# A change to a kernel

A Trainium2 kernel in Tile for eight cores. Each change is traced through the code before it is run; then its result is given, and at the end why.

## The inputs

From the reference program:

~~~python
kernel_name = 'mk_adaln_d1_jaxref_r8_3ce4e8'
_drawn_inputs = setup_float32
def setup_float32(seed: int=0):
    np.random.seed(seed)
    _w = jnp.asarray
    def _L0_attn_setup():
        import jax, jax.numpy as jnp
        import numpy as np
        B, S, D = (4, 256, 128)
        H = 16
        HD = D // H
        key = jax.random.key(0)
        ks = jax.random.split(key, 5)
        x = jax.random.normal(ks[0], (B, S, D), dtype=jnp.float32)
        w_qkv = jax.random.normal(ks[1], (3 * D, D), dtype=jnp.float32) * (1.0 / np.sqrt(D))
        b_qkv = jax.random.normal(ks[2], (3 * D,), dtype=jnp.float32) * 0.01
        w_out = jax.random.normal(ks[3], (D, D), dtype=jnp.float32) * (1.0 / np.sqrt(D))
        b_out = jax.random.normal(ks[4], (D,), dtype=jnp.float32) * 0.01
        return {'x': x, 'w_qkv': w_qkv, 'b_qkv': b_qkv, 'w_out': w_out, 'b_out': b_out}
    _L0_attn_in = _L0_attn_setup()
    def _L0_ffn_setup():
        import jax, jax.numpy as jnp
        import numpy as np
        import math
        DMODEL = 128
        DFF = 512
        NUM_EXPERTS = 8
        TOPK = 2
        CAP_FACTOR = 1.25
        EPS = 1.1920929e-07
        def _trunc_normal(key, shape, fan_in, scale=1.0):
            std = scale * (1.0 / fan_in) ** 0.5
            return jax.random.truncated_normal(key, -2.0, 2.0, shape, jnp.float32) * std
        key = jax.random.key(0)
        ks = jax.random.split(key, 5)
        return {'x': jax.random.normal(ks[0], (2, 256, DMODEL), jnp.float32), 'router_weight': _trunc_normal(ks[1], (NUM_EXPERTS, DMODEL), DMODEL), 'ff_pre_act_weight': _trunc_normal(ks[2], (NUM_EXPERTS, DFF, DMODEL), DMODEL), 'gate_weight': _trunc_normal(ks[3], (NUM_EXPERTS, DFF, DMODEL), DMODEL), 'ff_post_act_weight': _trunc_normal(ks[4], (NUM_EXPERTS, DMODEL, DFF), DFF)}
    _L0_ffn_in = _L0_ffn_setup()
    _L0_c = _w((lambda *s: np.random.randn(*s).astype(np.float32) * 0.05)(4, 128))
    _L0_wmod = _w((lambda *s: np.random.randn(*s).astype(np.float32) * 0.05)(128, 6 * 128) * 128 ** (-0.5))
    _d = {'L0_attn_x': _L0_attn_in['x'], 'L0_attn_w_qkv': _L0_attn_in['w_qkv'], 'L0_attn_b_qkv': _L0_attn_in['b_qkv'], 'L0_attn_w_out': _L0_attn_in['w_out'], 'L0_attn_b_out': _L0_attn_in['b_out'], 'L0_ffn_router_weight': _L0_ffn_in['router_weight'], 'L0_ffn_ff_pre_act_weight': _L0_ffn_in['ff_pre_act_weight'], 'L0_ffn_gate_weight': _L0_ffn_in['gate_weight'], 'L0_ffn_ff_post_act_weight': _L0_ffn_in['ff_post_act_weight'], 'L0_c': _L0_c, 'L0_wmod': _L0_wmod}
    _x0 = _d['L0_attn_x']
    _d['L0_attn_x'] = jax.random.normal(jax.random.fold_in(jax.random.key(0), 1), (4, 1024, 128), dtype=_x0.dtype)
    del _x0
    return _d
def setup_float32(seed=0):
    import zlib
    import numpy as np
    out = dict(_drawn_inputs(seed))
    spreads = {}
    factors = {'L0_attn_b_qkv': 8.0, 'L0_attn_b_out': 8.0}
    for name, (base, spread) in spreads.items():
        noise = np.random.default_rng([zlib.crc32(name.encode()), seed]).standard_normal(out[name].shape)
        drawn = base * np.exp(spread * noise) if base else spread * noise
        out[name] = jnp.asarray(drawn.astype(out[name].dtype))
    for name, factor in factors.items():
        out[name] = (out[name] * factor).astype(out[name].dtype)
    return out
def setup_inputs():
    return {k: jnp.asarray(v).astype(jnp.bfloat16) for k, v in setup_float32(0).items()}
~~~

## The kernel

This version passes the check below.

~~~python
import contextlib
import numpy as np
import ml_dtypes
import concourse.bass as bass
import concourse.tile as tile
from concourse import mybir
from concourse.kernels.custom_comms.mesh import tile_mesh_allgather_device
F32 = mybir.dt.float32
BF = mybir.dt.bfloat16
ALU = mybir.AluOpType
ACTF = mybir.ActivationFunctionType
AX = mybir.AxisListType
GROUPS = [list(range(8))]
ALLC = ("core_a", "core_b", "hbm")
NEG = -1.0e30
CAP = 64
def input_shard_spec():
    return {
        "L0_attn_x": (("core_a", "core_b"), None, None),
        "L0_c": (("core_a", "core_b"), None),
        "L0_ffn_ff_pre_act_weight": (ALLC, None, None),
        "L0_ffn_gate_weight": (ALLC, None, None),
        "L0_ffn_ff_post_act_weight": (ALLC, None, None),
    }
def _consts():
    ident = np.eye(128, dtype=np.float32)
    tri = np.triu(np.ones((128, 128), np.float32), 1)
    iota = np.tile(np.arange(1, CAP + 1, dtype=np.float32)[None, :], (128, 1))
    ones = np.ones((128, 128), np.float32)
    shared = np.concatenate([ident, tri, iota, ones], axis=1)
    per = []
    for p in (0, 1):
        k = np.arange(128)[:, None]
        q = np.arange(64)[None, :]
        m = np.where(k < 64, (k <= q), p == 1).astype(np.float32)
        perm = np.roll(np.eye(128, dtype=np.float32), 64 * p, axis=1)
        per.append(np.concatenate([perm, m, m], axis=1))
    hm = np.zeros((128, 16, 128), np.float32)
    for h in range(16):
        hm[8 * h : 8 * h + 8, h, :] = 1.0
    return (
        shared.astype(ml_dtypes.bfloat16),
        np.stack(per).astype(ml_dtypes.bfloat16),
        hm.reshape(128, 2048).astype(ml_dtypes.bfloat16),
    )
def kernel(tc, ins, outs):
    nc = tc.nc
    x_d = ins["L0_attn_x"]
    wqkv_d, bqkv_d = ins["L0_attn_w_qkv"], ins["L0_attn_b_qkv"]
    wo_d, bo_d = ins["L0_attn_w_out"], ins["L0_attn_b_out"]
    rw_d = ins["L0_ffn_router_weight"]
    wpre_d, wgate_d, wpost_d = (
        ins["L0_ffn_ff_pre_act_weight"],
        ins["L0_ffn_gate_weight"],
        ins["L0_ffn_ff_post_act_weight"],
    )
    c_d, wmod_d = ins["L0_c"], ins["L0_wmod"]
    out_d = outs[0]
    shared_np, per_np, hm_np = _consts()
    cs_d = nc.inline_tensor(shared_np, name="cshared")
    cm_d = nc.inline_tensor(per_np, name="cper")
    ch_d = nc.inline_tensor(hm_np, name="chm")
    with (
        contextlib.ExitStack() as stack,
        tc.tile_pool(name="const", bufs=1) as cp,
        tc.tile_pool(name="work", bufs=2) as wp,
        tc.tile_pool(name="small", bufs=3) as sp,
        tc.tile_pool(name="pp", bufs=3) as ppool,
        tc.tile_pool(name="psS", bufs=3, space=bass.MemoryType.PSUM) as psS,
        tc.tile_pool(name="psY", bufs=1, space=bass.MemoryType.PSUM) as psY,
        tc.tile_pool(name="psM", bufs=1, space=bass.MemoryType.PSUM) as psM,
    ):
        xt = cp.tile([128, 8, 128], BF, name="xt")
        xn = x_d[0].rearrange("(j t) d -> t j d", t=128)
        nc.sync.dma_start(out=xt[:, 0:2], in_=xn[:, 0:2])
        cc_ = cp.tile([128, 1], BF, name="ccol")
        nc.scalar.dma_start(out=cc_[:], in_=c_d.rearrange("a p -> p a"))
        wmod = cp.tile([128, 768], BF, name="wmod")
        nc.scalar.dma_start(out=wmod[:], in_=wmod_d[:, :])
        cs = cp.tile([128, 448], BF, name="cs")
        nc.gpsimd.dma_start(out=cs[:], in_=cs_d[:, :])
        ident, tri, iota1, ones = cs[:, 0:128], cs[:, 128:256], cs[:, 256:320], cs[:, 320:448]
        wq_n = cp.tile([128, 3, 128], BF, name="wq_n")
        nc.scalar.dma_start(out=wq_n[:], in_=wqkv_d.rearrange("(k o) d -> o k d", k=3))
        bq = cp.tile([128, 4], BF, name="bq")
        nc.gpsimd.dma_start(out=bq[:, 0:3], in_=bqkv_d.rearrange("(k o) -> o k", k=3))
        par = nc.sync.partition_id() % 2
        cper = cp.tile([128, 256], BF, name="cper")
        nc.sync.dma_start(out=cper[:], in_=cm_d[bass.ds(par, 1)].squeeze(0))
        perm, mk128 = cper[:, 0:128], cper[:, 128:256]
        nc.sync.dma_start(out=xt[:, 2:8], in_=xn[:, 2:8])
        hm = cp.tile([128, 16, 128], BF, name="hm")
        nc.sync.dma_start(out=hm[:].rearrange("p a b -> p (a b)"), in_=ch_d[:, :])
        we_n = cp.tile([128, 3, 512], BF, name="we_n")
        nc.sync.dma_start(
            out=we_n[:, 0].rearrange("p (c d) -> p c d", c=4),
            in_=wgate_d[0].rearrange("(c f) d -> f c d", c=4),
        )
        nc.sync.dma_start(
            out=we_n[:, 1].rearrange("p (c d) -> p c d", c=4),
            in_=wpre_d[0].rearrange("(c f) d -> f c d", c=4),
        )
        nc.sync.dma_start(out=we_n[:, 2], in_=wpost_d[0])
        xv2 = x_d[0].rearrange("(m s h i) d -> s h i m d", s=2, h=2, i=64)
        xo = cp.tile([128, 4, 128], BF, name="xo")
        nc.sync.dma_start(out=xo[0:64], in_=xv2[1][bass.ds(par, 1)].squeeze(0))
        nc.sync.dma_start(out=xo[64:128], in_=xv2[0][bass.ds(par, 1)].squeeze(0))
        wo_n = cp.tile([128, 128], BF, name="wo_n")
        nc.sync.dma_start(out=wo_n[:], in_=wo_d[:, :])
        rw_n = cp.tile([8, 128], BF, name="rw_n")
        nc.sync.dma_start(out=rw_n[:], in_=rw_d[:, :])
        nc.sync.dma_start(out=bq[:, 3:4], in_=bo_d.rearrange("(o k) -> o k", k=1))
        half = cp.tile([128, 1], F32, name="half")
        nc.vector.memset(half[:], -0.5)
        mhalf = half[:]
        dum = cp.tile([128, 1], F32, name="dum")
        nc.vector.memset(dum[:], 0.0)
        nc.scalar.activation(dum[:], dum[:], ACTF.Exp)
        V = cp.tile([128, 8, 16, 9], BF, name="V")
        nc.gpsimd.memset(V[:, :, :, 8:9], 1.0)
        st = cp.tile([128, 8, 6], F32, name="st1")
        mv = cp.tile([128, 8, 2], F32, name="mv1")
        rstd = cp.tile([128, 8], F32, name="rstd1")
        ve = cp.tile([128, 8], F32, name="ve1")
        xh = cp.tile([128, 8, 128], BF, name="xh")
        hT = cp.tile([128, 8, 128], BF, name="hT")
        QT = cp.tile([128, 512], BF, name="QT")
        KT = cp.tile([128, 1024], BF, name="KT")
        Qb = cp.tile([128, 4, 16, 128], BF, name="Qb")
        wT = cp.tile([128, 3, 128], BF, name="wT")
        mod = cp.tile([128, 8], F32, name="mod")
        oc = cp.tile([128, 2], F32, name="oc")
        qb = cp.tile([128, 2], F32, name="qb")
        def ln_stats(a, b):
            for j in range(a, b):
                nc.vector.bn_stats(st[:, j], xt[:, j])
                nc.vector.bn_aggr(mv[:, j], st[:, j])
            nc.vector.tensor_scalar(ve[:, a:b], mv[:, a:b, 1], 1e-5, None, ALU.add)
            nc.gpsimd.tensor_tensor(rstd[:, a:b], ve[:, a:b], mhalf.to_broadcast([128, b - a]), ALU.pow)
        def ln_xh(a, b):
            for j in range(a, b):
                nc.vector.tensor_scalar(xh[:, j], xt[:, j], mv[:, j, 0:1], rstd[:, j : j + 1], ALU.subtract, ALU.mult)
        def perm_mm(tp, a, b):
            for j in range(a, b):
                nc.tensor.matmul(tp[:, (j - a) * 128 : (j - a + 1) * 128], lhsT=xh[:, j], rhs=perm, start=True, stop=True, skip_group_check=True)
        def q_mm(ps, i):
            nc.tensor.matmul(ps[:, 0:64], lhsT=wT[:, 0], rhs=hT[:, 2 * i + 1, 0:64], start=True, stop=True, skip_group_check=True)
            nc.tensor.matmul(ps[:, 64:128], lhsT=wT[:, 0], rhs=hT[:, 2 * i, 0:64], start=True, stop=True, skip_group_check=True)
        def qb_mul(eng, i, a, b):
            eng.tensor_tensor(Qb[:, i, a:b], QT[:, i * 128 : (i + 1) * 128].unsqueeze(1).to_broadcast([128, b - a, 128]), hm[:, a:b], ALU.mult)
        def v_evac(eng, ps, a, b):
            o, n = V[:, a:b, :, 0:8], ps.rearrange("p (j h e) -> p j h e", j=b - a, h=16)
            if eng is nc.scalar:
                eng.activation(o, n, ACTF.Copy)
            else:
                eng.tensor_copy(o, n)
        th = sp.tile([128, 1], F32, name="cth")
        nc.scalar.activation(th[:], cc_[:], ACTF.Tanh, scale=0.5)
        th2 = sp.tile([128, 1], F32, name="cth2")
        nc.vector.tensor_scalar(th2[:], th[:], 0.5, 0.5, ALU.mult, ALU.add)
        sc = sp.tile([128, 1], BF, name="csil")
        nc.vector.tensor_tensor(sc[:], th2[:], cc_[:], ALU.mult)
        modp = psM.tile([128, 512], F32, name="m", tag="m")
        for k in range(6):
            nc.tensor.matmul(modp[:, k : k + 1], lhsT=wmod[:, k * 128 : (k + 1) * 128], rhs=sc[:], start=(k == 0), stop=True, skip_group_check=True)
        ln_stats(0, 2)
        nc.scalar.activation(mod[:, 0:6], modp[:, 0:6], ACTF.Copy)
        nc.vector.tensor_scalar(oc[:], mod[:, 1:5:3], 1.0, None, ALU.add)
        tpw = psS.tile([128, 2048], BF, name="tpw", tag="S")
        for k in range(3):
            nc.tensor.transpose(tpw[:, k * 128 : (k + 1) * 128], wq_n[:, k, :], ident)
        nc.scalar.activation(wT[:].rearrange("p a b -> p (a b)"), tpw[:, 0:384], ACTF.Copy)
        nc.gpsimd.tensor_scalar(qb[:, 0:1], bq[:, 0:1], 8.0 ** -0.5, None, ALU.mult)
        nc.gpsimd.tensor_copy(qb[:, 1:2], bq[:, 1:2])
        ln_xh(0, 2)
        ps0 = psS.tile([128, 1024], F32, name="ps0", tag="S")
        ps1 = psS.tile([128, 1024], F32, name="ps1", tag="S")
        perm_mm(ps0, 0, 2)
        nc.scalar.activation(hT[:, 0:2].rearrange("p a b -> p (a b)"), ps0[:, 0:256], ACTF.Identity, bias=mod[:, 0:1], scale=oc[:, 0:1])
        q_mm(ps1[:, 0:128], 0)
        nc.tensor.matmul(ps1[:, 512:768], lhsT=wT[:, 1], rhs=hT[:, 0:2].rearrange("p a b -> p (a b)"), start=True, stop=True, skip_group_check=True)
        for j in range(2):
            nc.tensor.matmul(ps0[:, 512 + j * 128 : 640 + j * 128], lhsT=hT[:, j], rhs=wT[:, 2], start=True, stop=True, skip_group_check=True)
        nc.scalar.activation(QT[:, 0:128], ps1[:, 0:128], ACTF.Identity, bias=qb[:, 0:1], scale=8.0 ** -0.5)
        nc.vector.tensor_scalar(KT[:, 0:256], ps1[:, 512:768], qb[:, 1:2], None, ALU.add)
        for z in range(4):
            qb_mul(nc.vector, 0, 4 * z, 4 * z + 4)
        v_evac(nc.scalar, ps0[:, 512:768], 0, 2)
        Pd = [cp.tile([128, 2, 512], BF, name=f"Pd{n}") for n in range(3)]
        P0 = [cp.tile([128, 2, 512], BF, name=f"P0{n}") for n in range(2)]
        for t in P0:
            nc.gpsimd.memset(t[:, :, 192:256], 0.0)
        for t in P0 + Pd:
            nc.gpsimd.memset(t[:, :, 448:512], 0.0)
        woT = cp.tile([128, 136], BF, name="woT")
        rwT = woT[:, 128:136]
        dgs = cp.tile([128, 128], BF, name="dgs")
        gbb = cp.tile([128, 128], F32, name="gbb")
        gg = cp.tile([128, 2], F32, name="gg")
        wmine = cp.tile([128, 1536], BF, name="wmine")
        wall = cp.tile([128, 8, 1536], BF, name="wall")
        def prep(a, b, tiles, dve_hT, qeng):
            n = b - a
            ln_stats(a, b)
            yield
            ln_xh(a, b)
            ps = psS.tile([128, 1024], F32, name="psx", tag="S")
            perm_mm(ps, a, b)
            yield
            o = hT[:, a:b].rearrange("p a b -> p (a b)")
            if dve_hT:
                nc.vector.tensor_scalar(o, ps[:, 0 : n * 128], oc[:, 0:1], mod[:, 0:1], ALU.mult, ALU.add)
            else:
                nc.scalar.activation(o, ps[:, 0 : n * 128], ACTF.Identity, bias=mod[:, 0:1], scale=oc[:, 0:1])
            yield
            ps2 = psS.tile([128, 1024], F32, name="psk", tag="S")
            for t, i in enumerate(tiles):
                q_mm(ps2[:, t * 128 : t * 128 + 128], i)
            nc.tensor.matmul(ps2[:, 512 : 512 + n * 128], lhsT=wT[:, 1], rhs=o, start=True, stop=True, skip_group_check=True)
            for j in range(a, b):
                nc.tensor.matmul(ps[:, 512 + (j - a) * 128 : 640 + (j - a) * 128], lhsT=hT[:, j], rhs=wT[:, 2], start=True, stop=True, skip_group_check=True)
            yield
            q0 = tiles[0] * 128
            nc.scalar.activation(QT[:, q0 : q0 + len(tiles) * 128], ps2[:, 0 : len(tiles) * 128], ACTF.Identity, bias=qb[:, 0:1], scale=8.0 ** -0.5)
            nc.vector.tensor_scalar(KT[:, a * 128 : b * 128], ps2[:, 512 : 512 + n * 128], qb[:, 1:2], None, ALU.add)
            if qeng is nc.vector:
                qb_mul(qeng, tiles[0], 0, 8)
            yield
            if qeng is nc.vector:
                qb_mul(qeng, tiles[0], 8, 16)
            else:
                for i in tiles:
                    qb_mul(qeng, i, 0, 16)
            v_evac(nc.vector, ps[:, 512 : 512 + n * 128], a, b)
            yield
        def misc_setup():
            sgn = sp.tile([128, 2], F32, name="sgn")
            gv = mod[:, 2:6:3]
            nc.vector.tensor_scalar(sgn[:], gv, 0.0, 2.0, ALU.is_ge, ALU.mult)
            nc.vector.tensor_scalar(sgn[:], sgn[:], -1.0, None, ALU.add)
            nc.vector.tensor_tensor(gg[:], gv, sgn[:], ALU.mult)
            nc.vector.scalar_tensor_tensor(gg[:], gg[:], 0.25, sgn[:], ALU.max, ALU.mult)
            wo_s = cp.tile([128, 128], BF, name="wo_s")
            nc.gpsimd.tensor_scalar(wo_s[:], wo_n[:], gg[:, 0:1], None, ALU.mult)
            dg = cp.tile([128, 128], BF, name="dg")
            nc.gpsimd.tensor_scalar(dg[:], ident, gg[:, 1:2], None, ALU.mult)
            yield
            bog = sp.tile([128, 2], F32, name="bog")
            nc.gpsimd.tensor_tensor(bog[:, 0:1], bq[:, 3:4], gg[:, 0:1], ALU.mult)
            nc.gpsimd.tensor_copy(bog[:, 1:2], bq[:, 2:3])
            tp = psM.tile([128, 1024], BF, name="m", tag="m")
            nc.tensor.transpose(tp[:, 0:128], wo_s[:], ident)
            nc.tensor.transpose(tp[:, 128:136], rw_n[:], ident[0:8, 0:8])
            nc.vector.tensor_copy(woT[:], tp[:, 0:136])
            t1 = cp.tile([128, 128], F32, name="t1")
            nc.gpsimd.tensor_scalar(t1[:], ident, bog[:, 0:1], None, ALU.mult)
            yield
            t2 = cp.tile([128, 128], F32, name="t2")
            nc.gpsimd.tensor_scalar(t2[:], woT[:, 0:128], bog[:, 1:2], None, ALU.mult)
            nc.gpsimd.tensor_tensor(dgs[:], t1[:], t2[:], ALU.add)
            bcp = psM.tile([128, 512], F32, name="m", tag="m")
            nc.tensor.matmul(bcp[:, 0:128], lhsT=ones, rhs=dg[:], start=True, stop=True)
            nc.vector.tensor_copy(gbb[:], bcp[:, 0:128])
            yield
        def weights():
            for m in range(3):
                tp = psM.tile([128, 1024], BF, name="m", tag="m")
                for c in range(4):
                    nc.tensor.transpose(tp[:, c * 128 : (c + 1) * 128], we_n[:, m, c * 128 : (c + 1) * 128], ident)
                yield
                nc.vector.tensor_copy(wmine[:, m * 512 : (m + 1) * 512], tp[:, 0:512])
                yield
            cc = stack.enter_context(tc.collective(replica_groups=GROUPS, shared_outs=[wall[:]], sems=1))
            (recv,) = cc.sems
            cc.remote_dma_broadcast_einops(wall[:], wmine[:], remote_sem=recv, repeat="R p f -> S p R f")
            hold.append((cc, recv))
            yield
        hold = []
        def weights_wait():
            cc, recv = hold.pop()
            cc.wait_inc(recv, 16, acquire=[wall[:]])
            stack.close()
        mine = cp.tile([128, 4, 128], BF, name="mine")
        cnt = {"d": 0, "z": 0}
        mk = mk128.unsqueeze(1).to_broadcast([128, 2, 128])
        def tile_units(i):
            out = []
            if i == 0:
                for hh in range(4):
                    pt = P0[cnt["z"] % 2]
                    cnt["z"] += 1
                    pieces = []
                    for bk in range(2):
                        for s in range(2):
                            h = hh * 4 + bk * 2 + s
                            pieces.append((bk, s * 256, h, 0, 0, 128))
                            pieces.append((bk, s * 256 + 128, h, 1, 0, 64))
                    vw = lambda t: t[:].rearrange("p b (s c) -> p b s c", s=2)[:, :, :, 0:192]
                    ms = []
                    for bk in range(2):
                        ms.append((nc.vector, lambda t, bk=bk: t[:, bk].rearrange("p (s c) -> p s c", s=2)[:, :, 64:192], mk))
                    out.append((i, pieces, pt, vw, ms))
                return out
            if i == 1:
                segs = [([0, 1, 2, 3], 0, True)]
            elif i == 2:
                segs = [([0, 1, 2], 0, False), ([3, 4, 5], 128, True)]
            else:
                segs = [([0, 1, 2, 3], 0, False), ([4, 5, 6, 7], 0, True)]
            for hp in range(8):
                for js, off, dg_ in segs:
                    pieces = []
                    for bk in range(2):
                        h = hp * 2 + bk
                        col = off
                        for j in js:
                            w = 64 if j == 2 * i + 1 else 128
                            pieces.append((bk, col, h, j, 0, w))
                            col += w
                    if dg_:
                        pt = Pd[cnt["d"] % 3]
                        cnt["d"] += 1
                        ms = [(nc.vector, lambda t: t[:, :, 320:448], mk)]
                    else:
                        pt = None
                        ms = []
                    vw = lambda t, off=off, col=col: t[:, :, off:col]
                    out.append((i, pieces, pt, vw, ms))
            return out
        def emit_qk(u):
            i, pieces = u[0], u[1]
            S = psS.tile([128, 2, 512], F32, name="Sc", tag="S")
            for (bk, col, h, j, qo, w) in pieces:
                nc.tensor.matmul(
                    S[:, bk, col : col + w],
                    lhsT=KT[:, j * 128 : (j + 1) * 128],
                    rhs=Qb[:, i, h, qo : qo + w],
                    start=True, stop=True, skip_group_check=True,
                )
            return S
        def emit_exp(u, S):
            pt = u[2]
            if pt is None:
                pt = ppool.tile([128, 2, 512], BF, name="Pf")
            nc.scalar.activation(u[3](pt), u[3](S), ACTF.Exp)
            for (eng, sl, m_) in u[4]:
                eng.tensor_tensor(sl(pt), sl(pt), m_, ALU.mult)
            return pt
        def emit_pv(u, pt, y, first):
            for (bk, col, h, j, qo, w) in u[1]:
                nc.tensor.matmul(
                    y[:, h, :], lhsT=pt[:, bk, col : col + 128], rhs=V[:, j, h, :],
                    start=first, stop=True, skip_group_check=True,
                )
                first = False
        def post(i, y):
            rD = sp.tile([128, 16], F32, name="rD")
            nc.vector.reciprocal(rD[:], y[:, :, 8])
            yn = wp.tile([128, 16, 8], BF, name="yn")
            nc.vector.tensor_tensor(yn[:], y[:, :, 0:8], rD[:].unsqueeze(2).to_broadcast([128, 16, 8]), ALU.mult)
            yield
            tp = psM.tile([128, 1024], BF, name="m", tag="m")
            nc.tensor.transpose(tp[:, 0:128], yn[:].rearrange("p a b -> p (a b)"), ident)
            yT = wp.tile([128, 128], BF, name="yT")
            nc.vector.tensor_copy(yT[:], tp[:, 0:128])
            yield
            po = psM.tile([128, 512], F32, name="m", tag="m")
            nc.tensor.matmul(po[:, 0:128], lhsT=ones, rhs=dgs[:], start=True, stop=False)
            nc.tensor.matmul(po[:, 0:128], lhsT=yT[:], rhs=woT[:, 0:128], start=False, stop=True)
            x1 = wp.tile([128, 128], F32, name="x1")
            nc.vector.tensor_tensor(x1[:], xo[:, i], po[:, 0:128], ALU.add)
            st2 = sp.tile([128, 6], F32, name="st2")
            nc.vector.bn_stats(st2[:], x1[:])
            mv2 = sp.tile([128, 2], F32, name="mv2")
            nc.vector.bn_aggr(mv2[:], st2[:])
            rs = sp.tile([128, 1], F32, name="rs2")
            ve2 = sp.tile([128, 1], F32, name="ve2")
            nc.vector.tensor_scalar(ve2[:], mv2[:, 1:2], 1e-5, None, ALU.add)
            nc.gpsimd.tensor_tensor(rs[:], ve2[:], mhalf, ALU.pow)
            yield
            xh2 = wp.tile([128, 128], BF, name="xh2")
            nc.vector.tensor_scalar(xh2[:], x1[:], mv2[:, 0:1], rs[:], ALU.subtract, ALU.mult)
            tp = psM.tile([128, 1024], BF, name="m", tag="m")
            nc.tensor.transpose(tp[:, 0:128], xh2[:], ident)
            yield
            h2T = wp.tile([128, 128], BF, name="h2T")
            nc.vector.tensor_scalar(h2T[:], tp[:, 0:128], oc[:, 1:2], mod[:, 3:4], ALU.mult, ALU.add)
            pl = psM.tile([128, 512], F32, name="m", tag="m")
            nc.tensor.matmul(pl[:, 0:8], lhsT=h2T[:], rhs=rwT, start=True, stop=True)
            yield
            lg = sp.tile([128, 8], F32, name="lg")
            nc.vector.tensor_copy(lg[:], pl[:, 0:8])
            m8 = sp.tile([128, 8], F32, name="m8")
            nc.vector.max(m8[:], lg[:])
            M = sp.tile([128, 8], BF, name="M")
            nc.vector.tensor_scalar(M[:], lg[:], m8[:, 1:2], None, ALU.is_ge)
            nh = sp.tile([128, 1], F32, name="nh")
            nc.vector.tensor_scalar(nh[:], m8[:, 1:2], -0.5, None, ALU.mult)
            pp = psM.tile([128, 512], F32, name="m", tag="m")
            nc.tensor.matmul(pp[:, 0:8], lhsT=tri, rhs=M[:], start=True, stop=True)
            T = sp.tile([128, 1], F32, name="T")
            nc.scalar.activation(T[:], m8[:, 0:1], ACTF.Tanh, bias=nh[:], scale=0.5)
            yield
            pm = sp.tile([128, 8], BF, name="pm")
            nc.vector.scalar_tensor_tensor(pm[:], pp[:, 0:8], 1.0, M[:], ALU.add, ALU.mult)
            P = wp.tile([128, 8, CAP], BF, name="P")
            nc.vector.tensor_tensor(P[:], pm[:].unsqueeze(2).to_broadcast([128, 8, CAP]), iota1.unsqueeze(1).to_broadcast([128, 8, CAP]), ALU.is_equal)
            pg = psM.tile([128, 512], F32, name="m", tag="m")
            nc.tensor.matmul(pg[:], lhsT=xh2[:], rhs=P[:].rearrange("p a b -> p (a b)"), start=True, stop=True)
            w2 = sp.tile([128, 1], F32, name="w2")
            nc.vector.tensor_scalar(w2[:], T[:], -0.5, 0.5, ALU.mult, ALU.add)
            A = sp.tile([128, 8], F32, name="A")
            nc.vector.tensor_scalar(A[:], lg[:], m8[:, 0:1], T[:], ALU.is_equal, ALU.mult)
            W = sp.tile([128, 8], BF, name="W")
            nc.vector.scalar_tensor_tensor(W[:], A[:], w2[:], M[:], ALU.add, ALU.mult)
            yield
            hG = wp.tile([128, 8, CAP], BF, name="hG")
            nc.scalar.activation(hG[:].rearrange("p a b -> p (a b)"), pg[:], ACTF.Identity, bias=mod[:, 3:4], scale=oc[:, 1:2])
            Pw = wp.tile([128, 8, CAP], BF, name="Pw")
            nc.gpsimd.tensor_tensor(Pw[:], P[:], W[:].unsqueeze(2).to_broadcast([128, 8, CAP]), ALU.mult)
            yield
            if hold:
                weights_wait()
            acts = []
            for k in range(4):
                gp = psS.tile([128, 2, 512], F32, name="gp", tag="S")
                for m in range(2):
                    for e in range(2):
                        for c in range(4):
                            o = (c * 2 + e) * CAP
                            nc.tensor.matmul(
                                gp[:, m, o : o + CAP],
                                lhsT=wall[:, 2 * k + e, m * 512 + c * 128 : m * 512 + (c + 1) * 128],
                                rhs=hG[:, 2 * k + e], start=True, stop=True, skip_group_check=True,
                            )
                if k == 1:
                    tp = psM.tile([128, 1024], BF, name="m", tag="m")
                    for kk in range(4):
                        nc.tensor.transpose(tp[:, kk * 128 : (kk + 1) * 128], Pw[:, 2 * kk : 2 * kk + 2].rearrange("p a b -> p (a b)"), ident)
                    PT = wp.tile([128, 4, 128], BF, name="PT")
                yield
                t = wp.tile([128, 512], BF, name="tanh")
                nc.scalar.activation(t[:], gp[:, 0], ACTF.Tanh, scale=0.5)
                if k == 1:
                    nc.vector.tensor_copy(PT[:].rearrange("p a b -> p (a b)"), tp[:, 0:512])
                u = wp.tile([128, 512], BF, name="u")
                nc.vector.scalar_tensor_tensor(u[:], t[:], 1.0, gp[:, 0], ALU.add, ALU.mult)
                a = wp.tile([128, 4, 2, CAP], BF, name=f"a{k}")
                nc.vector.scalar_tensor_tensor(a[:].rearrange("p a b c -> p (a b c)"), gp[:, 1], 0.5, u[:], ALU.mult, ALU.mult)
                acts.append(a)
                yield
            pe = psM.tile([128, 4, 128], F32, name="m", tag="m")
            for k in range(4):
                for e in range(2):
                    for c in range(4):
                        nc.tensor.matmul(
                            pe[64 * e : 64 * e + 64, k], lhsT=acts[k][:, c, e],
                            rhs=wall[:, 2 * k + e, 1024 + c * 128 : 1024 + (c + 1) * 128],
                            start=(k == 0 and c == 0), stop=(c == 3), skip_group_check=True,
                        )
            yield
            eo = wp.tile([128, 4, 128], BF, name="eo")
            nc.vector.tensor_tensor(eo[:], pe[:], gbb[:].unsqueeze(1).to_broadcast([128, 4, 128]), ALU.mult)
            yield
            pf = psM.tile([128, 512], F32, name="m", tag="m")
            for k in range(4):
                nc.tensor.matmul(pf[:, 0:128], lhsT=PT[:, k], rhs=eo[:, k], start=(k == 0), stop=(k == 3))
            nc.vector.tensor_tensor(mine[:, i], x1[:], pf[:, 0:128], ALU.add)
            yield
        bg = []
        def advance(n):
            while n > 0 and bg:
                try:
                    next(bg[0])
                    n -= 1
                except StopIteration:
                    bg.pop(0)
        def drain(g):
            while g in bg:
                advance(1)
        preps = {1: prep(2, 4, [1], False, nc.vector), 2: prep(4, 8, [2, 3], True, nc.gpsimd)}
        bg += [preps[1], misc_setup(), weights(), preps[2]]
        quota = {0: 3, 1: 2, 2: 2, 3: 2}
        units = [u for i in range(4) for u in tile_units(i)]
        y, prev = None, -1
        S = emit_qk(units[0])
        for n, u in enumerate(units):
            i = u[0]
            if n + 1 < len(units):
                ni = units[n + 1][0]
                if ni != i and ni in preps:
                    drain(preps[ni])
                Sn = emit_qk(units[n + 1])
            pt = emit_exp(u, S)
            first = i != prev
            prev = i
            advance(quota[i])
            if first:
                y = psY.tile([128, 16, 9], F32, name="y")
            emit_pv(u, pt, y, first)
            if n + 1 == len(units) or units[n + 1][0] != i:
                bg.append(post(i, y))
            S = Sn
        advance(10000)
        every = cp.tile([128, 8, 512], BF, name="every")
        tile_mesh_allgather_device(tc, every[:], mine[:].rearrange("p a b -> p (a b)"), "R p f -> S p R f", replica_groups=GROUPS)
        ev = every[:].rearrange("p (b h) (m d) -> p b h m d", h=2, d=128)
        ov = out_d.rearrange("b (m s h i) d -> s b i h m d", s=2, h=2, i=64)
        for s in range(2):
            for b in range(4):
                for hh in range(2):
                    eng = nc.sync if hh else nc.scalar
                    eng.dma_start(out=ov[s, b, :, hh], in_=ev[64 * (1 - s) : 64 * (1 - s) + 64, b, hh])
~~~

## The check

Each version is built for the chip and then run in the instruction-level simulator with its race detector on. The run must end, and the outputs must be finite and agree with the reference within bounds. A version can fail by a data race, a semaphore race, a deadlock, NaN or inf, wrong values, a read of memory that it has not written, or a refusal by the build. The simulator fills memory that was never written with NaN and refuses most reads of bytes that still belong to an earlier tile. Tile gives a tile its slot at its first write; tiles of one tag take their slots in the order in which the code first writes them, while other ready work may be reordered; a deadlock over slots is found when the kernel is built.

## Change 1, to the kernel above

~~~diff
--- before.py
+++ after.py
@@ -110,6 +110,9 @@
         rw_n = cp.tile([8, 128], BF, name="rw_n")
         nc.sync.dma_start(out=rw_n[:], in_=rw_d[:, :])
         nc.sync.dma_start(out=bq[:, 3:4], in_=bo_d.rearrange("(o k) -> o k", k=1))
+        ET = mybir.EngineType
+        sched = stack.enter_context(contextlib.ExitStack())
+        sched.enter_context(tc.manual_schedule(engines={ET.PE, ET.Activation, ET.DVE, ET.Pool}))
         half = cp.tile([128, 1], F32, name="half")
         nc.vector.memset(half[:], -0.5)
         mhalf = half[:]
@@ -270,16 +273,17 @@
                 yield
                 nc.vector.tensor_copy(wmine[:, m * 512 : (m + 1) * 512], tp[:, 0:512])
                 yield
-            cc = stack.enter_context(tc.collective(replica_groups=GROUPS, shared_outs=[wall[:]], sems=1))
+            cc = cstack.enter_context(tc.collective(replica_groups=GROUPS, shared_outs=[wall[:]], sems=1))
             (recv,) = cc.sems
             cc.remote_dma_broadcast_einops(wall[:], wmine[:], remote_sem=recv, repeat="R p f -> S p R f")
             hold.append((cc, recv))
             yield
         hold = []
+        cstack = contextlib.ExitStack()
         def weights_wait():
             cc, recv = hold.pop()
             cc.wait_inc(recv, 16, acquire=[wall[:]])
-            stack.close()
+            cstack.close()
         mine = cp.tile([128, 4, 128], BF, name="mine")
         cnt = {"d": 0, "z": 0}
         mk = mk128.unsqueeze(1).to_broadcast([128, 2, 128])
@@ -502,6 +506,7 @@
                 bg.append(post(i, y))
             S = Sn
         advance(10000)
+        sched.close()
         every = cp.tile([128, 8, 512], BF, name="every")
         tile_mesh_allgather_device(tc, every[:], mine[:].rearrange("p a b -> p (a b)"), "R p f -> S p R f", replica_groups=GROUPS)
         ev = every[:].rearrange("p (b h) (m d) -> p b h m d", h=2, d=128)
~~~

### Trace

1. The diff, hunk by hunk.
 - Hunk 1 binds `ET`, enters an inner `ExitStack` named `sched`, and opens `tc.manual_schedule(engines={PE, Activation, DVE, Pool})` after the loads. No buffer or shape changes.
 - Hunk 2 moves the weight collective from `stack` to `cstack`, touching `wall`, `wmine` and `recv`. `weights_wait` now closes `cstack`.
 - Hunk 3 runs `sched.close()` after `advance(10000)` and before the final all-gather.

2. Are the names bound in time? `cstack = contextlib.ExitStack()` stands after the `weights` body, but `weights()` first runs inside the main loop, when `cstack` exists. `weights_wait` closes only the collective, after `cc.wait_inc(recv, 16, acquire=[wall[:]])`, so `sched` stays open. Closed by the loop's position.

3. What does the context alter? The body of `manual_schedule` is not printed and the Trainium skill does not say. Its name and engine set indicate that the four engines keep the written order, instead of the scheduler moving ready work forward. Semaphores and slot waits would remain. The question is therefore whether the written order on each engine agrees with the slot releases.

4. PSUM slots of tag "S": each tile is 4 KiB, two banks, three slots, plus one bank each for psY and psM, 8 in all. At n=0, S0 follows tpw, and S1 and psx follow ps0 and ps1, each after its written readers. At n=1, S2 follows S0 and psk follows S1. In the worst alignment psx, psk and S(n) are live when `emit_qk(units[n + 1])` is written. Its slot is then freed by `emit_exp(u, S)` on ScalarE, which needs nothing from the new S. No cycle arises there.

5. Tag "m" has one slot. Only `bg[0]` is advanced, so generators do not interleave. Within `post`, po is read by x1 before the next tp, pl by lg before pp, pp by pm before pg, pg by hG before the k == 1 transpose, and that tp by PT before pe. Every reader is written before the next tile's first write.

6. psY has one slot: `y = psY.tile(...)`, written by `emit_pv`. Its readers are `nc.vector.reciprocal(rD[:], y[:, :, 8])` and the `yn` multiply, in the first step of `post`. Are those readers written before the next y? Count generator steps: prep 6, misc_setup 3, weights 7. `StopIteration` costs no step.

7. Tile 0 has units n=0..3 with quota 3. n=0 and n=1 take six steps of preps[1]; n=2 takes three of misc_setup; n=3 takes three of weights. After n=3, `bg.append(post(i, y))` leaves weights (4 steps left), preps[2] (6), post(0).

8. Tile 1 has n=4..11 with quota 2. At n=4, two weights steps run, then a new y is made and `emit_pv` writes it. n=5 finishes weights; n=6, 7, 8 run preps[2]; n=9 at last writes rD and yn for y0. So the PV matmuls of n=4 through n=8 are written before the readers of the old y.

9. Follow TensorE in written order. It finishes S5, then reaches PV of unit 4, whose first write needs the psY slot. That slot is released only after VectorE runs rD and yn of post(0). S6, written at n=5, stands behind this matmul on TensorE.

10. Follow VectorE in written order. Before rD stand the masks of units 4 to 9, written by `eng.tensor_tensor(sl(pt), sl(pt), m_, ALU.mult)`. The mask of unit 6 needs its exp, which needs S6. S6 is behind PV of unit 4, which waits for rD, which is behind that mask. The cycle closes. The Trainium skill's page on PSUM calls the VectorE queue strict FIFO, and its TensorE page allows only LDWEIGHTS to move ahead, with matmuls in program order. The chip opens no way round.

11. Why could the earlier version pass? rD depends only on PV of unit 3, so a reordering scheduler can put it ahead of later masks and the preps[2] work. Hunk 1 takes that freedom away on both engines. A second y slot does not exist: `name="psY", bufs=1`.

12. Remaining place: `sched.close()` follows all of `post(3)`, so `mine` is complete in written order before the all-gather reads it. No new fault.

13. The finding is the psY cycle at n=4. It is fixed by counts and is met on every run if the context keeps written order; the remaining doubt is only the unprinted context. It should appear as a slot deadlock when the kernel is built, before any value can be wrong.

Verdict before the run: it deadlocks (chance of passing: 6 in 100).

### Result

The version deadlocked.

~~~text
concourse.bass_interp.DeadlockException: Deadlock detected!
Tile y_399 (needed by I-400, InstMatmult from kernel.py::355) is waiting for a slot of tag 'y' (without tag= or offset=, a tile's tag is its name) of pool 'psY' (bufs=1); all of that tag's slots are held by y_267.
If the tiles on a line above must be live at the same time, raise bufs= for their tag or give some of them another tag.
Core 0, ins I-401, InstMatmult from kernel.py::355 deadlocked waiting for instruction I-400, InstMatmult from kernel.py::355 to start in instruction I-401
Core 0, ins I-402, InstMatmult from kernel.py::355 deadlocked waiting for instruction I-401, InstMatmult from kernel.py::355 to start in instruction I-402
Core 0, ins I-407, InstMatmult from kernel.py::355 deadlocked waiting for instruction I-406, InstMatmult from kernels/tile_own_f
~~~

## Trying a fix

Steps 8 to 10 found this fault: y_399, needed by matmul I-400, waits for the one psY slot (bufs=1) held by y_267. The repair must write the rD and yn readers at the tile's end, ahead of the next masks and PV matmuls.

~~~diff
--- before.py
+++ after.py
@@ -505,4 +505,5 @@
             if n + 1 == len(units) or units[n + 1][0] != i:
                 bg.append(post(i, y))
+                next(bg[-1])
             S = Sn
         advance(10000)
~~~

The first step of post(0) now stands before the mask of unit 4 on VectorE and depends only on PV through unit 3, so psY is released before its next write. That step takes no psM tile, and yn0 is transposed at n=9, before yn1 and yn2 need its two buffers. Other posts follow the same order. The main risk is a second ordering wait around tag S or the collective, where counting finds no cycle. Chance of passing: 84 in 100.

The patched version passed the check.

The run confirms that the patched version builds and passes; it was not run on a chip. The patch cures the fault and gives up only the freedom to write the two y reads later; the change stays whole. The sentence before the patch that the repair "must write" them "ahead of the next masks" is too strong: the mask of unit 4 may come first, since its scores precede that PV. Another place is after `emit_exp` of the new tile's first unit, before `emit_pv`.

## Why change 1 failed

A tag with one slot gives it to a new tile once the old tile's last access, here its last reader, has run. Under `tc.manual_schedule` each named engine keeps its written order, so that reader must not stand behind work that waits for the new tile's first write. The rule is borne out by the same reads and writes of y passing without the context. There the scheduler could put the ready rD ahead of later work.

On a chip. The build stops while the instructions are being ordered, so no program exists and nothing reaches a chip.

The trace in hindsight. The forecast before the run of change 1 was right, and by the real cause. Steps 8 to 10 decide it and hold.

Step 11 is false where it says "rD depends only on PV of unit 3": it reads column 8 of all sixteen heads, so it needs the PV of units 0 to 3, four heads each. The conclusion stands, since all four precede unit 4. Step 4 places S0 at n=0, but `S = emit_qk(units[0])` stands before the loop; the slot order it gives is unchanged.

Step 3 rested on a guess about the unprinted context. The printed chain names only matmuls, so it does not settle the guess alone. The deadlock of lines that passed without the context, and the pass of the patched version once the two reads were written earlier, bear out that written order is kept. That pass also supports steps 4, 5 and 12: no slot deadlock in "S" or "m" appeared under the same schedule context.

To carry over. When a change fixes the engines to the written order, find for each tag, with one slot or more, where each engine's last access to the tile whose slot is reused is written, counting generator steps and quotas. Check that neither any of these accesses nor anything written ahead of it on its engine depends, directly or through other engines, on the new tile's first write or on work queued behind it.
